# A change to a kernel

A Trainium2 kernel in Tile for eight cores. Each change is traced through the code before it is run; then its result is given, and at the end why.

## The inputs

From the reference program:

~~~python
kernel_name = 'mk_early_fusion_d1_tok_img1024_r4_a8685e'
~~~

The reference program's inputs, by name, type and shape, before any split over the cores:

~~~text
x: bfloat16 [8, 256, 64, 2]
txt: bfloat16 [8, 512, 256]
L0_tok_log_dt: bfloat16 [256]
L0_tok_inv_A_real: bfloat16 [256, 64]
L0_tok_A_imag: bfloat16 [256, 64]
L0_tok_B_ri: bfloat16 [256, 64, 2]
L0_attn_Wq: bfloat16 [256, 1024]
L0_attn_Wk: bfloat16 [256, 256]
L0_attn_Wv: bfloat16 [256, 256]
L0_attn_Wo: bfloat16 [1024, 256]
L0_ffn_Wr: bfloat16 [256, 8]
L0_ffn_br: bfloat16 [8]
L0_ffn_W1: bfloat16 [8, 256, 512]
L0_ffn_b1: bfloat16 [8, 512]
L0_ffn_W2: bfloat16 [8, 512, 256]
L0_ffn_b2: bfloat16 [8, 256]
~~~

## The kernel

This version passes the check below.

~~~python
import numpy as np
import concourse.bass as bass
import concourse.tile as tile
from concourse import mybir
F32 = mybir.dt.float32
F16 = mybir.dt.float16
BF16 = mybir.dt.bfloat16
ACT = mybir.ActivationFunctionType
ALU = mybir.AluOpType
GROUPS = [list(range(8))]
EPS = 1e-5
NTXT = 512
NTOK = 256
L = 768
def input_shard_spec():
    c = ("core_a", "core_b", "hbm")
    return {
        "x": (None, c, None, None),
        "txt": (c, None, None),
        "L0_tok_log_dt": (c,),
        "L0_tok_inv_A_real": (c, None),
        "L0_tok_A_imag": (c, None),
        "L0_tok_B_ri": (c, None, None),
    }
def rope_table():
    inv = 1.0 / 10000.0 ** (np.arange(0, 64, 2, dtype=np.float64) / 64)
    f = np.arange(L, dtype=np.float64)[None, :] * inv[:, None]
    cos, sin = np.cos(f), np.sin(f)
    c64 = np.concatenate([cos, cos], 0)
    s64 = np.concatenate([-sin, sin], 0)
    return np.stack([np.tile(c64, (2, 1)), np.tile(s64, (2, 1))], 1).astype(np.float16)
def kernel(tc, ins, outs):
    nc = tc.nc
    out = outs[0]
    PS = bass.MemoryType.PSUM
    pe, dve, act, pool = nc.tensor, nc.vector, nc.scalar, nc.gpsimd
    cs_d = nc.inline_tensor(rope_table(), name="rope_cs")
    idb_d = nc.inline_tensor(np.eye(128, dtype=np.float32), name="ident_f32")
    with (
        tc.tile_pool(name="w", bufs=1) as wp,
        tc.tile_pool(name="wk", bufs=2) as wk,
        tc.tile_pool(name="pp", bufs=1) as pp,
        tc.tile_pool(name="sh", bufs=1) as sh_pool,
        tc.tile_pool(name="ps_s", bufs=2, space=PS) as ps_s,
        tc.tile_pool(name="ps_o", bufs=2, space=PS) as ps_o,
        tc.tile_pool(name="ps_m", bufs=2, space=PS) as ps_m,
    ):
        txt_sb = wp.tile([128, 4, 256], BF16, name="txt_sb")
        nc.sync.dma_start(txt_sb[:], ins["txt"][0].rearrange("(t p) d -> p t d", p=128))
        idf = wp.tile([128, 128], F32, name="idf")
        nc.scalar.dma_start(idf[:], idb_d[:])
        wqk = wp.tile([128, 2, 1280], BF16, name="wqk")
        nc.sync.dma_start(wqk[:, :, 1024:1280], ins["L0_attn_Wk"][:, :].rearrange("(k p) n -> p k n", p=128))
        wq_src = ins["L0_attn_Wq"][:, :].rearrange("(k p) (a s g d) -> p k a s g d", p=128, a=2, s=2, g=4)
        wq_dst = wqk[:, :, 0:1024].rearrange("p k (a g s d) -> p k a g s d", a=2, g=4, s=2)
        for a in range(2):
            for s in range(2):
                for k in range(2):
                    nc.sync.dma_start(wq_dst[:, k, a, :, s, :], wq_src[:, k, a, s])
        a32 = wp.tile([32, 2, 64], BF16, name="a32")
        b32 = wp.tile([32, 64, 2], BF16, name="b32")
        ldt = wp.tile([32, 1], BF16, name="ldt")
        nc.scalar.dma_start(ldt[:], ins["L0_tok_log_dt"][:].unsqueeze(1))
        nc.scalar.dma_start(a32[:, 0, :], ins["L0_tok_inv_A_real"][:, :])
        nc.sync.dma_start(a32[:, 1, :], ins["L0_tok_A_imag"][:, :])
        nc.sync.dma_start(b32[:], ins["L0_tok_B_ri"][:, :, :])
        xs = wp.tile([128, 2, 64, 2], BF16, name="xs")
        nc.sync.dma_start(
            xs[:], ins["x"][:, :, :, :].rearrange("c h n r -> (c h) (n r)").rearrange("(t p) f -> p t f", p=128)
            .rearrange("p t (n r) -> p t n r", r=2)
        )
        cs = wp.tile([128, 2, L], F16, name="cs")
        nc.sync.dma_start(cs[:], cs_d[:, :, :])
        wv = wp.tile([128, 2, 256], BF16, name="wv")
        nc.sync.dma_start(wv[:], ins["L0_attn_Wv"][:, :].rearrange("(k p) n -> p k n", p=128))
        wo = wp.tile([128, 8, 256], BF16, name="wo")
        nc.sync.dma_start(wo[:], ins["L0_attn_Wo"][:, :].rearrange("(k p) n -> p k n", p=128))
        wr = wp.tile([128, 2, 8], BF16, name="wr")
        nc.sync.dma_start(wr[:], ins["L0_ffn_Wr"][:, :].rearrange("(k p) n -> p k n", p=128))
        br = wp.tile([128, 8], BF16, name="br")
        nc.sync.dma_start(br[:], ins["L0_ffn_br"][:].partition_broadcast(128))
        b1r = wp.tile([32, 128], BF16, name="b1r")
        nc.sync.dma_start(b1r[:], ins["L0_ffn_b1"][:, :].rearrange("e (f p) -> (e f) p", p=128))
        b2s = wp.tile([8, 256], BF16, name="b2s")
        nc.sync.dma_start(b2s[:], ins["L0_ffn_b2"][:, :])
        w1 = wp.tile([128, 8, 2, 512], BF16, name="w1")
        w2 = wp.tile([128, 8, 4, 256], BF16, name="w2")
        for e0 in (0, 4):
            nc.sync.dma_start(w1[:, e0:e0 + 4], ins["L0_ffn_W1"][e0:e0 + 4].rearrange("e (k p) n -> p e k n", p=128))
            nc.sync.dma_start(w2[:, e0:e0 + 4], ins["L0_ffn_W2"][e0:e0 + 4].rearrange("e (k p) n -> p e k n", p=128))
        idh = wp.tile([128, 128], F16, name="idh")
        dve.tensor_copy(idh[:], idf[:])
        idb = wp.tile([128, 128], BF16, name="idb")
        dve.tensor_copy(idb[:], idf[:])
        wsw = wp.tile([128, 2, 1280], BF16, name="wsw")
        for kt in range(2):
            src = wqk[:, kt, :].rearrange("p (h s d) -> p h s d", s=2, d=32)
            dst = wsw[:, kt, :].rearrange("p (h s d) -> p h s d", s=2, d=32)
            for s in range(2):
                dve.tensor_copy(dst[:, :, s, :], src[:, :, 1 - s, :])
        xnT = wp.tile([128, 2, L], F16, name="xnT")
        qT = wp.tile([128, 8, L], F16, name="qT")
        kT = wp.tile([128, 2, L], F16, name="kT")
        vt = wp.tile([128, 6, 4, 65], F16, name="vt")
        dve.memset(vt[:, :, :, 64:65], 1.0)
        xtok = wp.tile([128, 2, 256], F32, name="xtok")
        def resid(t):
            return xtok[:, t, :] if t < 2 else txt_sb[:, t - 2, :]
        def layer_norm(srcs, dst, tag):
            n = len(srcs)
            mv = wk.tile([128, n, 2], F32, name="mv" + tag, tag="mv" + tag)
            for i, s in enumerate(srcs):
                st = wk.tile([128, 6], F32, name="st" + tag, tag="st")
                dve.bn_stats(st[:], s)
                dve.bn_aggr(mv[:, i, :], st[:])
            r = wk.tile([128, n], F32, name="rs" + tag, tag="rs" + tag)
            ve = wk.tile([128, n], F32, name="ve" + tag, tag="ve" + tag)
            dve.tensor_scalar(ve[:], mv[:, :, 1], EPS, None, op0=ALU.add)
            act.activation(r[:], ve[:], ACT.Ln)
            act.activation(r[:], r[:], ACT.Exp, scale=-0.5)
            nb = wk.tile([128, n], F32, name="nb" + tag, tag="nb" + tag)
            dve.scalar_tensor_tensor(nb[:], mv[:, :, 0], -1.0, r[:], op0=ALU.mult, op1=ALU.mult)
            for i, s in enumerate(srcs):
                if i % 2 == 0:
                    act.activation(dst[:, i, :], s, ACT.Identity, scale=r[:, i:i + 1], bias=nb[:, i:i + 1])
                else:
                    dve.tensor_scalar(dst[:, i, :], s, r[:, i:i + 1], nb[:, i:i + 1], op0=ALU.mult, op1=ALU.add)
        def transpose_x(xn, n, dstT, c0):
            pt = ps_m.tile([128, 2, n, 128], F16, name="pt", tag="m")
            for i in range(n):
                for k in range(2):
                    pe.transpose(pt[:, k, i, :], xn[:, i, k * 128:(k + 1) * 128], idh[:])
            act.activation(dstT[:, 0, c0:c0 + 128 * n], pt[:, 0].rearrange("p a b -> p (a b)"), ACT.Copy)
            dve.tensor_copy(dstT[:, 1, c0:c0 + 128 * n], pt[:, 1].rearrange("p a b -> p (a b)"))
        def qk_cols(w, j):
            return lambda k: w[:, k, j * 128:(j + 1) * 128]
        def project(j, c0, n, dst, add_eng):
            ps = ps_s.tile([128, 2, 512], F32, name="ps_q", tag="s")
            for v, w in enumerate((wqk, wsw)):
                cols = qk_cols(w, j)
                for k in range(2):
                    pe.matmul(ps[:, v, 0:n], cols(k), xnT[:, k, c0:c0 + n], start=k == 0, stop=k == 1)
            t = wk.tile([128, 2, 512], F16, name="t_rope", tag="t_rope", bufs=3)
            dve.tensor_tensor(t[:, :, 0:n], ps[:, :, 0:n], cs[:, :, c0:c0 + n], op=ALU.mult)
            add_eng.tensor_tensor(dst, t[:, 0, 0:n], t[:, 1, 0:n], op=ALU.add)
        def project_v(t):
            ps = ps_m.tile([128, 256], F32, name="ps_v", tag="m")
            for k in range(2):
                pe.matmul(ps[:], xnT[:, k, t * 128:(t + 1) * 128], wv[:, k, :], start=k == 0, stop=k == 1)
            dve.tensor_copy(vt[:, t, :, 0:64], ps[:].rearrange("p (v d) -> p v d", v=4))
        def scores(j, kt, c0, n, p):
            ps = ps_s.tile([128, 2, 512], F32, name="ps_s", tag="s")
            kp = j // 4
            for s in range(2):
                pe.matmul(ps[:, s, 0:n], kT[64 * s:64 * s + 64, kp, kt * 128:(kt + 1) * 128],
                          qT[64 * s:64 * s + 64, j, c0:c0 + n], start=True, stop=True)
            act.activation(p[:, :, 0:n], ps[:, :, 0:n], ACT.Exp, scale=0.125)
        rinv = wp.tile([128, 6, 16], F32, name="rinv")
        on = wp.tile([128, 6, 16, 64], F16, name="on")
        def values(j, kts, ptiles, t0, nt):
            kp, g = divmod(j, 4)
            for s in range(2):
                head = 8 * kp + 4 * s + g
                po = ps_o.tile([128, 4, 65], F32, name="po", tag="o")
                for i, kt in enumerate(kts):
                    for q in range(nt):
                        pe.matmul(po[:, q, :], ptiles[kt][:, s, q * 128:(q + 1) * 128], vt[:, kt, 2 * kp + s, :],
                                  start=i == 0 and q == 0, stop=i == len(kts) - 1, skip_group_check=True)
                r = rinv[:, t0:t0 + nt, head]
                dve.reciprocal(r, po[:, 0:nt, 64])
                dve.tensor_tensor(on[:, t0:t0 + nt, head, :], po[:, 0:nt, 0:64],
                                  r.unsqueeze(2).to_broadcast([128, nt, 64]), op=ALU.mult)
        h2 = wp.tile([128, 6, 256], F32, name="h2")
        def out_proj(t):
            pt = ps_m.tile([128, 8, 128], F16, name="pt_o", tag="m")
            flat = on[:, t].rearrange("p h d -> p (h d)")
            for i in range(8):
                pe.transpose(pt[:, i, :], flat[:, i * 128:(i + 1) * 128], idh[:])
            oT = wk.tile([128, 8, 128], F16, name="oT", tag="oT")
            dve.tensor_copy(oT[:], pt[:])
            ph = ps_m.tile([128, 256], F32, name="ps_h", tag="m")
            for i in range(8):
                pe.matmul(ph[:], oT[:, i, :], wo[:, i, :], start=i == 0, stop=i == 7)
            dve.tensor_tensor(h2[:, t, :], ph[:], resid(t), op=ALU.add)
        xn_txt = wk.tile([128, 4, 256], F16, name="xn_txt", tag="xn")
        layer_norm([txt_sb[:, i, :] for i in range(4)], xn_txt, "a")
        transpose_x(xn_txt, 4, xnT, NTOK)
        project(8, NTOK, NTXT, kT[:, 0, NTOK:L], dve)
        project(0, NTOK, NTXT, qT[:, 0, NTOK:L], dve)
        pr = ps_o.tile([128, 5, 16], F32, name="pr", tag="o")
        for hh in range(2):
            idc = idb[0:32, hh * 16:hh * 16 + 16]
            o = slice(hh * 64, hh * 64 + 64)
            pe.matmul(pr[o, 0, :], ldt[:].to_broadcast([32, 64]), idc, start=True, stop=True)
            pe.matmul(pr[o, 1, :], a32[:, 0, :], idc, start=True, stop=True)
            pe.matmul(pr[o, 2, :], a32[:, 1, :], idc, start=True, stop=True)
            pe.matmul(pr[o, 3, :], b32[:, :, 0], idc, start=True, stop=True)
            pe.matmul(pr[o, 4, :], b32[:, :, 1], idc, start=True, stop=True)
        pc = ps_m.tile([128, 2, 2, 64], F32, name="pc", tag="m")
        idv = idb[:].rearrange("p (c h j) -> p c h j", c=4, h=2)
        for hh in range(2):
            for r in range(2):
                for t in range(2):
                    pe.matmul(pc[hh * 64:hh * 64 + 64, r, t, :], xs[:, t, :, r], idv[:, :, hh, :], start=True, stop=True)
        dea = wk.tile([128, 2, 16], F32, name="dea", bufs=1)
        act.activation(dea[:], pr[:, 0:2, :], ACT.Exp)
        z = wk.tile([128, 2, 16], F32, name="z", bufs=1)
        dve.scalar_tensor_tensor(z[:, 0, :], dea[:, 1, :], -0.5, dea[:, 0, :], op0=ALU.mult, op1=ALU.mult)
        dve.scalar_tensor_tensor(z[:, 1, :], pr[:, 2, :], 0.5, dea[:, 0, :], op0=ALU.mult, op1=ALU.mult)
        zz = wk.tile([128, 2, 16], F32, name="zz", bufs=1)
        dve.tensor_tensor(zz[:], z[:], z[:], op=ALU.mult)
        s2 = wk.tile([128, 4, 16], F32, name="s2", bufs=1)
        dve.tensor_tensor(s2[:, 0, :], zz[:, 0, :], zz[:, 1, :], op=ALU.add)
        dve.tensor_scalar(s2[:, 3, :], s2[:, 0, :], -1.0, 1.0, op0=ALU.mult, op1=ALU.add)
        dve.scalar_tensor_tensor(s2[:, 1, :], z[:, 0, :], -2.0, s2[:, 0, :], op0=ALU.mult, op1=ALU.add)
        dve.tensor_scalar(s2[:, 1, :], s2[:, 1, :], 1.0, None, op0=ALU.add)
        dve.reciprocal(s2[:, 2, :], s2[:, 1, :])
        W = sh_pool.tile([128, 2, 65, 16], F32, name="W", offset=0)
        dve.memset(W[:, 0, 0, :], 1.0)
        dve.memset(W[:, 1, 0, :], 0.0)
        dve.tensor_tensor(W[:, 0, 1, :], s2[:, 3, :], s2[:, 2, :], op=ALU.mult)
        dve.scalar_tensor_tensor(W[:, 1, 1, :], z[:, 1, :], 2.0, s2[:, 2, :], op0=ALU.mult, op1=ALU.mult)
        T = sh_pool.tile([128, 2, 32, 16], F32, name="cT", offset=12416)
        U = sh_pool.tile([128, 2, 32, 16], F32, name="cU", offset=16512)
        def cmul(dr, di, a, b, shape, tag):
            m = shape[2]
            ar = a.to_broadcast(shape)
            Tv, Uv = T[:, :, 0:m, :], U[:, :, 0:m, :]
            dve.tensor_tensor(Tv, ar, b[:, 0:1].to_broadcast(shape), op=ALU.mult)
            dve.tensor_tensor(Uv, ar, b[:, 1:2].to_broadcast(shape), op=ALU.mult)
            dve.tensor_tensor(dr, Tv[:, 0], Uv[:, 1], op=ALU.subtract)
            dve.tensor_tensor(di, Tv[:, 1], Uv[:, 0], op=ALU.add)
        m = 1
        while m < 64:
            cmul(W[:, 0, m + 1:2 * m + 1, :], W[:, 1, m + 1:2 * m + 1, :],
                 W[:, :, 1:m + 1, :], W[:, :, m:m + 1, :], [128, 2, m, 16], "w")
            m *= 2
        E = wk.tile([128, 2, 4, 16], F32, name="E", bufs=1)
        dve.tensor_copy(E[:, :, 0, :], W[:, :, 0, :])
        dve.tensor_copy(E[:, :, 1, :], W[:, :, 64, :])
        cmul(E[:, 0, 2:3, :], E[:, 1, 2:3, :], E[:, :, 1:2, :], E[:, :, 1:2, :], [128, 2, 1, 16], "e")
        cmul(E[:, 0, 3:4, :], E[:, 1, 3:4, :], E[:, :, 1:2, :], E[:, :, 2:3, :], [128, 2, 1, 16], "e")
        Bs = wk.tile([128, 2, 1, 16], F32, name="Bs", bufs=1)
        dve.tensor_copy(Bs[:, :, 0, :], pr[:, 3:5, :])
        BE = wk.tile([128, 2, 4, 16], F32, name="BE", bufs=1)
        cmul(BE[:, 0], BE[:, 1], E[:], Bs[:], [128, 2, 4, 16], "b")
        C = wk.tile([128, 2, 8, 16], F32, name="C", bufs=1)
        act.activation(C[:], pc[:].rearrange("p r t (c j) -> p r (t c) j", j=16), ACT.Copy)
        G16 = sh_pool.tile([128, 2, 16, 4, 8], F16, name="G16", offset=20608)
        W16 = sh_pool.tile([128, 2, 16, 64], F16, name="W16", offset=8320)
        for r in range(2):
            act.activation(W16[:, r].rearrange("p j a -> p a j"), W[:, r, 0:64, :], ACT.Copy)
        for b in range(4):
            sh = [128, 2, 8, 16]
            Tv, Uv = T[:, :, 0:8, :], U[:, :, 0:8, :]
            dve.tensor_tensor(Tv, C[:], BE[:, 0:1, b:b + 1, :].to_broadcast(sh), op=ALU.mult)
            dve.tensor_tensor(Uv, C[:], BE[:, 1:2, b:b + 1, :].to_broadcast(sh), op=ALU.mult)
            gr = G16[:, 0, :, b, :].rearrange("p j c -> p c j")
            gi = G16[:, 1, :, b, :].rearrange("p j c -> p c j")
            dve.tensor_tensor(gr, Tv[:, 0], Uv[:, 1], op=ALU.subtract)
            dve.scalar_tensor_tensor(gi, Tv[:, 1], -1.0, Uv[:, 0], op0=ALU.mult, op1=ALU.subtract)
        snd = wp.tile([128, 8, 2, 32], F32, name="snd")
        rcv = wp.tile([128, 8, 2, 32], F32, name="rcv")
        kps = [ps_o.tile([128, 16, 2, 8], F32, name="kps%d" % hh, tag="o") for hh in range(2)]
        for j in range(16):
            for bh in range(2):
                for r in range(2):
                    for hh in range(2):
                        h = slice(hh * 64, hh * 64 + 64)
                        rhs = G16[h, r, j].rearrange("p (k b) c -> p k b c", b=2)[:, :, bh, :]
                        pe.matmul(kps[hh][bh * 64:bh * 64 + 64, j], W16[h, r, j, :], rhs, start=r == 0, stop=r == 1)
        for hh in range(2):
            act.activation(snd[:, :, :, hh * 16:hh * 16 + 16].rearrange("p c k j -> p j k c"), kps[hh][:], ACT.Copy, scale=2.0)
        with tc.collective(replica_groups=GROUPS, shared_outs=[rcv[:]], sems=1) as cc:
            inc = cc.remote_dma_broadcast_einops(
                rcv[:].rearrange("p c k h -> p c (k h)"), snd[:].rearrange("p c k h -> p c (k h)"),
                remote_sem=cc.sems[0], rearrange="R P S F -> S P R F")
            cc.wait_inc(cc.sems[0], inc, acquire=[rcv[:]])
        NP1 = 4
        P = {}
        TXTK = [2, 3, 4, 5]
        def p_tile(j, kt):
            return pp.tile([128, 2, 512], BF16, name="p_%d_%d" % (j, kt), tag="p", bufs=21)
        def first_phase(j):
            if j:
                project(j, NTOK, NTXT, qT[:, j, NTOK:L], pool)
            for kt in TXTK:
                P[j, kt] = p_tile(j, kt)
                scores(j, kt, NTOK, NTXT, P[j, kt])
        for t in range(2, 6):
            project_v(t)
        for j in range(NP1):
            first_phase(j)
        project(9, NTOK, NTXT, kT[:, 1, NTOK:L], dve)
        pt = ps_o.tile([128, 2, 256], F32, name="pt_tok", tag="o")
        rcl = wp.tile([128, 2, 8, 32], F32, name="rcl")
        dve.tensor_copy(rcl[:].rearrange("p k c h -> p c k h"), rcv[:])
        for t in range(2):
            for k in range(2):
                pe.transpose(pt[:, t, k * 128:(k + 1) * 128],
                             rcl[:, k, 4 * t:4 * t + 4, :].rearrange("p c h -> p (c h)"), idf[:])
        dve.tensor_copy(xtok[:], pt[:])
        xn_tok = wk.tile([128, 2, 256], F16, name="xn_tok", tag="xn")
        layer_norm([xtok[:, i, :] for i in range(2)], xn_tok, "b")
        transpose_x(xn_tok, 2, xnT, 0)
        for kp in range(2):
            project(8 + kp, 0, NTOK, kT[:, kp, 0:NTOK], dve)
        for t in range(2):
            project_v(t)
        def finish_pair(j):
            for kt in (0, 1):
                P[j, kt] = p_tile(j, kt)
                scores(j, kt, NTOK, NTXT, P[j, kt])
            values(j, TXTK + [0, 1], {kt: P[j, kt] for kt in range(6)}, 2, 4)
        for j in range(8):
            if j >= NP1:
                first_phase(j)
            else:
                pass
            finish_pair(j)
            project(j, 0, NTOK, qT[:, j, 0:NTOK], pool)
        def image_pair(j):
            pts = {}
            for kt in range(0, 6, 2):
                p = pp.tile([128, 2, 2, 256], BF16, name="pb", tag="p", bufs=21)
                ps = ps_s.tile([128, 2, 2, 256], F32, name="ps_b", tag="s")
                kp = j // 4
                for i in range(2):
                    for s in range(2):
                        pe.matmul(ps[:, s, i, :], kT[64 * s:64 * s + 64, kp, (kt + i) * 128:(kt + i + 1) * 128],
                                  qT[64 * s:64 * s + 64, j, 0:256], start=True, stop=True)
                act.activation(p[:], ps[:], ACT.Exp, scale=0.125)
                pts[kt] = p[:, :, 0, :]
                pts[kt + 1] = p[:, :, 1, :]
            values(j, list(range(6)), pts, 0, 2)
        pb1 = ps_m.tile([128, 32], F32, name="pb1", tag="m")
        pe.matmul(pb1[:], b1r[:], idb[0:32, 0:32], start=True, stop=True)
        b1T = wp.tile([128, 8, 4], F32, name="b1T")
        dve.tensor_copy(b1T[:].rearrange("p e f -> p (e f)"), pb1[:])
        x2T = wp.tile([128, 2, L], F16, name="x2T")
        gate = wp.tile([128, 6, 8], F32, name="gate")
        acc = h2
        def router(t0, nt):
            xn = wk.tile([128, 4, 256], F16, name="xn2", tag="xn2")
            layer_norm([h2[:, t0 + i, :] for i in range(nt)], xn, "c%d" % nt)
            transpose_x(xn, nt, x2T, t0 * 128)
            pl = ps_m.tile([128, 4, 8], F32, name="pl", tag="m")
            lg = wk.tile([128, 4, 8], F32, name="lg", tag="lg")
            m8 = wk.tile([128, 4, 8], F32, name="m8", tag="m8")
            for i in range(nt):
                for k in range(2):
                    pe.matmul(pl[:, i, :], x2T[:, k, (t0 + i) * 128:(t0 + i + 1) * 128], wr[:, k, :], start=k == 0, stop=k == 1)
            dve.tensor_tensor(lg[:, 0:nt], pl[:, 0:nt], br[:].unsqueeze(1).to_broadcast([128, nt, 8]), op=ALU.add)
            for i in range(nt):
                dve.max(m8[:, i, :], lg[:, i, :])
            sh = [128, nt, 8]
            keep = wk.tile([128, 4, 8], F32, name="keep", tag="keep")
            ex = wk.tile([128, 4, 8], F32, name="ex", tag="ex")
            dve.tensor_tensor(keep[:, 0:nt], lg[:, 0:nt], m8[:, 0:nt, 1:2].to_broadcast(sh), op=ALU.is_ge)
            dve.tensor_tensor(ex[:, 0:nt], lg[:, 0:nt], m8[:, 0:nt, 0:1].to_broadcast(sh), op=ALU.subtract)
            act.activation(ex[:, 0:nt], ex[:, 0:nt], ACT.Exp)
            dve.tensor_tensor(ex[:, 0:nt], ex[:, 0:nt], keep[:, 0:nt], op=ALU.mult)
            sm = wk.tile([128, 4], F32, name="sm", tag="sm")
            dve.reduce_sum(sm[:, 0:nt], ex[:, 0:nt], axis=mybir.AxisListType.X)
            dve.reciprocal(sm[:, 0:nt], sm[:, 0:nt])
            dve.tensor_tensor(gate[:, t0:t0 + nt, :], ex[:, 0:nt], sm[:, 0:nt].unsqueeze(2).to_broadcast(sh), op=ALU.mult)
            g16 = wk.tile([128, 4, 8], F16, name="g16", tag="g16")
            dve.tensor_copy(g16[:, 0:nt], gate[:, t0:t0 + nt, :])
            pg = ps_m.tile([8, 4, 128], F16, name="pg", tag="m")
            for i in range(nt):
                pe.transpose(pg[:, i, :], g16[:, i, :], idh[:])
            gT = wk.tile([8, 4, 128], F16, name="gT", tag="gT")
            dve.tensor_copy(gT[:, 0:nt], pg[:, 0:nt])
            for i in range(0, nt, 2):
                pa = ps_m.tile([128, 2, 256], F32, name="pa", tag="m")
                for q in range(2):
                    pe.matmul(pa[:, q, :], gT[:, i + q, :], b2s[:], start=True, stop=True)
                dve.tensor_tensor(acc[:, t0 + i:t0 + i + 2, :], pa[:], h2[:, t0 + i:t0 + i + 2, :], op=ALU.add)
        res = wp.tile([128, 6, 256], BF16, name="res")
        def experts(t0, nt):
            n = nt * 128
            for e in range(8):
                hT = wk.tile([128, 4, 512], F16, name="hT", tag="hT", bufs=2)
                for f in range(4):
                    ph = ps_m.tile([128, 512], F32, name="ph", tag="m")
                    for k in range(2):
                        pe.matmul(ph[:, 0:n], w1[:, e, k, f * 128:(f + 1) * 128], x2T[:, k, t0 * 128:t0 * 128 + n], start=k == 0, stop=k == 1)
                    dve.tensor_scalar(hT[:, f, 0:n], ph[:, 0:n], b1T[:, e, f:f + 1], 0.0, op0=ALU.add, op1=ALU.max)
                for i in range(0, nt, 2):
                    py = ps_o.tile([128, 2, 256], F32, name="py", tag="o")
                    for q in range(2):
                        for f in range(4):
                            pe.matmul(py[:, q, :], hT[:, f, (i + q) * 128:(i + q + 1) * 128], w2[:, e, f, :], start=f == 0, stop=f == 3)
                    for q in range(2):
                        t = t0 + i + q
                        dst = acc[:, t, :] if e < 7 else res[:, t, :]
                        dve.scalar_tensor_tensor(dst, py[:, q, :], gate[:, t, e:e + 1], acc[:, t, :], op0=ALU.mult, op1=ALU.add)
        land = [sh_pool.tile([128, 8, 512], BF16, name="land%d" % i, offset=8192 * i) for i in range(3)]
        def send(i):
            src = res[:, 2 * i:2 * i + 2, :].rearrange("p t d -> p (t d)")
            with tc.collective(replica_groups=GROUPS, shared_outs=[land[i][:]], sems=1) as cc:
                inc = cc.remote_dma_broadcast_einops(land[i][:], src, remote_sem=cc.sems[0], repeat="R p f -> S p R f")
                cc.wait_inc(cc.sems[0], inc, acquire=[land[i][:]])
            for q in range(2):
                t = 2 * i + q
                nc.sync.dma_start(out[:, t * 128:(t + 1) * 128, :].rearrange("c p d -> p c d"),
                                  land[i][:, :, q * 256:(q + 1) * 256])
        for t in range(2, 6):
            out_proj(t)
        router(2, 4)
        for j in range(8):
            image_pair(j)
        experts(2, 4)
        send(1)
        send(2)
        for t in range(2):
            out_proj(t)
        router(0, 2)
        experts(0, 2)
        send(0)
~~~

## The check

Each version is built for the chip and then run in the instruction-level simulator with its race detector on. The run must end, and the outputs must be finite and agree with the reference within bounds. A version can fail by a data race, a semaphore race, a deadlock, NaN or inf, wrong values, a read of memory that it has not written, or a refusal by the build. The simulator fills memory that was never written with NaN and refuses most reads of bytes that still belong to an earlier tile. Tile gives a tile its slot at its first write; tiles of one tag take their slots in the order in which the code first writes them, while other ready work may be reordered; a deadlock over slots is found when the kernel is built.

## Change 1, to the kernel above

~~~diff
--- before.py
+++ after.py
@@ -45,6 +45,7 @@
         tc.tile_pool(name="ps_o", bufs=2, space=PS) as ps_o,
         tc.tile_pool(name="ps_m", bufs=2, space=PS) as ps_m,
     ):
+        act.preload_act_table_set("natural_log_exp_and_others")
         txt_sb = wp.tile([128, 4, 256], BF16, name="txt_sb")
         nc.sync.dma_start(txt_sb[:], ins["txt"][0].rearrange("(t p) d -> p t d", p=128))
         idf = wp.tile([128, 128], F32, name="idf")
@@ -53,51 +54,48 @@
         nc.sync.dma_start(wqk[:, :, 1024:1280], ins["L0_attn_Wk"][:, :].rearrange("(k p) n -> p k n", p=128))
         wq_src = ins["L0_attn_Wq"][:, :].rearrange("(k p) (a s g d) -> p k a s g d", p=128, a=2, s=2, g=4)
         wq_dst = wqk[:, :, 0:1024].rearrange("p k (a g s d) -> p k a g s d", a=2, g=4, s=2)
-        for a in range(2):
+        def load_wq(a):
             for s in range(2):
                 for k in range(2):
                     nc.sync.dma_start(wq_dst[:, k, a, :, s, :], wq_src[:, k, a, s])
+        load_wq(0)
         a32 = wp.tile([32, 2, 64], BF16, name="a32")
         b32 = wp.tile([32, 64, 2], BF16, name="b32")
         ldt = wp.tile([32, 1], BF16, name="ldt")
         nc.scalar.dma_start(ldt[:], ins["L0_tok_log_dt"][:].unsqueeze(1))
         nc.scalar.dma_start(a32[:, 0, :], ins["L0_tok_inv_A_real"][:, :])
         nc.sync.dma_start(a32[:, 1, :], ins["L0_tok_A_imag"][:, :])
+        cs = wp.tile([128, 2, L], F16, name="cs")
+        nc.sync.dma_start(cs[:], cs_d[:, :, :])
         nc.sync.dma_start(b32[:], ins["L0_tok_B_ri"][:, :, :])
         xs = wp.tile([128, 2, 64, 2], BF16, name="xs")
         nc.sync.dma_start(
             xs[:], ins["x"][:, :, :, :].rearrange("c h n r -> (c h) (n r)").rearrange("(t p) f -> p t f", p=128)
             .rearrange("p t (n r) -> p t n r", r=2)
         )
-        cs = wp.tile([128, 2, L], F16, name="cs")
-        nc.sync.dma_start(cs[:], cs_d[:, :, :])
         wv = wp.tile([128, 2, 256], BF16, name="wv")
         nc.sync.dma_start(wv[:], ins["L0_attn_Wv"][:, :].rearrange("(k p) n -> p k n", p=128))
+        load_wq(1)
         wo = wp.tile([128, 8, 256], BF16, name="wo")
-        nc.sync.dma_start(wo[:], ins["L0_attn_Wo"][:, :].rearrange("(k p) n -> p k n", p=128))
         wr = wp.tile([128, 2, 8], BF16, name="wr")
-        nc.sync.dma_start(wr[:], ins["L0_ffn_Wr"][:, :].rearrange("(k p) n -> p k n", p=128))
         br = wp.tile([128, 8], BF16, name="br")
-        nc.sync.dma_start(br[:], ins["L0_ffn_br"][:].partition_broadcast(128))
         b1r = wp.tile([32, 128], BF16, name="b1r")
-        nc.sync.dma_start(b1r[:], ins["L0_ffn_b1"][:, :].rearrange("e (f p) -> (e f) p", p=128))
         b2s = wp.tile([8, 256], BF16, name="b2s")
-        nc.sync.dma_start(b2s[:], ins["L0_ffn_b2"][:, :])
         w1 = wp.tile([128, 8, 2, 512], BF16, name="w1")
         w2 = wp.tile([128, 8, 4, 256], BF16, name="w2")
-        for e0 in (0, 4):
-            nc.sync.dma_start(w1[:, e0:e0 + 4], ins["L0_ffn_W1"][e0:e0 + 4].rearrange("e (k p) n -> p e k n", p=128))
-            nc.sync.dma_start(w2[:, e0:e0 + 4], ins["L0_ffn_W2"][e0:e0 + 4].rearrange("e (k p) n -> p e k n", p=128))
+        def late_loads():
+            nc.sync.dma_start(wo[:], ins["L0_attn_Wo"][:, :].rearrange("(k p) n -> p k n", p=128))
+            nc.sync.dma_start(wr[:], ins["L0_ffn_Wr"][:, :].rearrange("(k p) n -> p k n", p=128))
+            nc.sync.dma_start(br[:], ins["L0_ffn_br"][:].partition_broadcast(128))
+            nc.sync.dma_start(b1r[:], ins["L0_ffn_b1"][:, :].rearrange("e (f p) -> (e f) p", p=128))
+            nc.sync.dma_start(b2s[:], ins["L0_ffn_b2"][:, :])
+        def load_experts(e, n):
+            nc.sync.dma_start(w1[:, e:e + n], ins["L0_ffn_W1"][e:e + n].rearrange("e (k p) n -> p e k n", p=128))
+            nc.sync.dma_start(w2[:, e:e + n], ins["L0_ffn_W2"][e:e + n].rearrange("e (k p) n -> p e k n", p=128))
         idh = wp.tile([128, 128], F16, name="idh")
         dve.tensor_copy(idh[:], idf[:])
         idb = wp.tile([128, 128], BF16, name="idb")
         dve.tensor_copy(idb[:], idf[:])
-        wsw = wp.tile([128, 2, 1280], BF16, name="wsw")
-        for kt in range(2):
-            src = wqk[:, kt, :].rearrange("p (h s d) -> p h s d", s=2, d=32)
-            dst = wsw[:, kt, :].rearrange("p (h s d) -> p h s d", s=2, d=32)
-            for s in range(2):
-                dve.tensor_copy(dst[:, :, s, :], src[:, :, 1 - s, :])
         xnT = wp.tile([128, 2, L], F16, name="xnT")
         qT = wp.tile([128, 8, L], F16, name="qT")
         kT = wp.tile([128, 2, L], F16, name="kT")
@@ -132,44 +130,59 @@
                     pe.transpose(pt[:, k, i, :], xn[:, i, k * 128:(k + 1) * 128], idh[:])
             act.activation(dstT[:, 0, c0:c0 + 128 * n], pt[:, 0].rearrange("p a b -> p (a b)"), ACT.Copy)
             dve.tensor_copy(dstT[:, 1, c0:c0 + 128 * n], pt[:, 1].rearrange("p a b -> p (a b)"))
-        def qk_cols(w, j):
-            return lambda k: w[:, k, j * 128:(j + 1) * 128]
-        def project(j, c0, n, dst, add_eng):
-            ps = ps_s.tile([128, 2, 512], F32, name="ps_q", tag="s")
-            for v, w in enumerate((wqk, wsw)):
-                cols = qk_cols(w, j)
+        def project(cols, dst, add_eng):
+            n = cols[0][2]
+            m = len(cols)
+            ps = ps_m.tile([128, m, n], F32, name="ps_q", tag="m")
+            for i, (j, c0, _) in enumerate(cols):
                 for k in range(2):
-                    pe.matmul(ps[:, v, 0:n], cols(k), xnT[:, k, c0:c0 + n], start=k == 0, stop=k == 1)
-            t = wk.tile([128, 2, 512], F16, name="t_rope", tag="t_rope", bufs=3)
-            dve.tensor_tensor(t[:, :, 0:n], ps[:, :, 0:n], cs[:, :, c0:c0 + n], op=ALU.mult)
-            add_eng.tensor_tensor(dst, t[:, 0, 0:n], t[:, 1, 0:n], op=ALU.add)
+                    pe.matmul(ps[:, i, :], wqk[:, k, j * 128:(j + 1) * 128], xnT[:, k, c0:c0 + n],
+                              start=k == 0, stop=k == 1)
+            c0 = cols[0][1]
+            q16 = wk.tile([128, m, n], F16, name="q16", tag="q16", bufs=3)
+            act.activation(q16[:], ps[:], ACT.Copy)
+            qs = wk.tile([128, m, n], F16, name="qs", tag="qs", bufs=3)
+            for o in range(4):
+                last = nc.sync.dma_start(qs[32 * o:32 * o + 32], q16[32 * (o ^ 1):32 * (o ^ 1) + 32])
+            sh = [128, m, n]
+            t = wk.tile([128, m, n], F16, name="t_rope", tag="t_rope", bufs=2)
+            dve.tensor_tensor(t[:], q16[:], cs[:, 0:1, c0:c0 + n].to_broadcast(sh), op=ALU.mult)
+            u = wk.tile([128, m, n], F16, name="u_rope", tag="u_rope", bufs=2)
+            dve.tensor_tensor(u[:], qs[:], cs[:, 1:2, c0:c0 + n].to_broadcast(sh), op=ALU.mult)
+            add_eng.tensor_tensor(dst, t[:], u[:], op=ALU.add)
+            return last
         def project_v(t):
             ps = ps_m.tile([128, 256], F32, name="ps_v", tag="m")
             for k in range(2):
                 pe.matmul(ps[:], xnT[:, k, t * 128:(t + 1) * 128], wv[:, k, :], start=k == 0, stop=k == 1)
             dve.tensor_copy(vt[:, t, :, 0:64], ps[:].rearrange("p (v d) -> p v d", v=4))
-        def scores(j, kt, c0, n, p):
-            ps = ps_s.tile([128, 2, 512], F32, name="ps_s", tag="s")
+        def scores(j, kt, c0):
+            p = pp.tile([128, 2, 2, 256], BF16, name="p", tag="p", bufs=22)
+            ps = ps_s.tile([128, 2, 2, 256], F32, name="ps_s", tag="s")
             kp = j // 4
-            for s in range(2):
-                pe.matmul(ps[:, s, 0:n], kT[64 * s:64 * s + 64, kp, kt * 128:(kt + 1) * 128],
-                          qT[64 * s:64 * s + 64, j, c0:c0 + n], start=True, stop=True)
-            act.activation(p[:, :, 0:n], ps[:, :, 0:n], ACT.Exp, scale=0.125)
+            for i in range(2):
+                for s in range(2):
+                    pe.matmul(ps[:, s, i, :], kT[64 * s:64 * s + 64, kp, (kt + i) * 128:(kt + i + 1) * 128],
+                              qT[64 * s:64 * s + 64, j, c0:c0 + 256], start=True, stop=True)
+            act.activation(p[:], ps[:], ACT.Exp, scale=0.125)
+            return p
         rinv = wp.tile([128, 6, 16], F32, name="rinv")
         on = wp.tile([128, 6, 16, 64], F16, name="on")
-        def values(j, kts, ptiles, t0, nt):
+        def values(j, pt, t0):
             kp, g = divmod(j, 4)
-            for s in range(2):
-                head = 8 * kp + 4 * s + g
-                po = ps_o.tile([128, 4, 65], F32, name="po", tag="o")
-                for i, kt in enumerate(kts):
-                    for q in range(nt):
-                        pe.matmul(po[:, q, :], ptiles[kt][:, s, q * 128:(q + 1) * 128], vt[:, kt, 2 * kp + s, :],
-                                  start=i == 0 and q == 0, stop=i == len(kts) - 1, skip_group_check=True)
-                r = rinv[:, t0:t0 + nt, head]
-                dve.reciprocal(r, po[:, 0:nt, 64])
-                dve.tensor_tensor(on[:, t0:t0 + nt, head, :], po[:, 0:nt, 0:64],
-                                  r.unsqueeze(2).to_broadcast([128, nt, 64]), op=ALU.mult)
+            po = ps_o.tile([128, 2, 2, 65], F32, name="po", tag="o")
+            first = True
+            for i, kt in enumerate((2, 4, 0)):
+                for d in range(2):
+                    for s in range(2):
+                        for q in range(2):
+                            pe.matmul(po[:, s, q, :], pt[kt][:, s, d, q * 128:(q + 1) * 128], vt[:, kt + d, 2 * kp + s, :],
+                                      start=first, stop=i == 2 and d == 1, skip_group_check=True)
+                            first = False
+            hv = rinv[:, t0:t0 + 2, 8 * kp:8 * kp + 8].rearrange("p t (s g) -> p s t g", g=4)[:, :, :, g]
+            dve.reciprocal(hv, po[:, :, :, 64])
+            ov = on[:, t0:t0 + 2, 8 * kp:8 * kp + 8, :].rearrange("p t (s g) d -> p s t g d", g=4)[:, :, :, g, :]
+            dve.tensor_tensor(ov, po[:, :, :, 0:64], hv.unsqueeze(3).to_broadcast([128, 2, 2, 64]), op=ALU.mult)
         h2 = wp.tile([128, 6, 256], F32, name="h2")
         def out_proj(t):
             pt = ps_m.tile([128, 8, 128], F16, name="pt_o", tag="m")
@@ -185,8 +198,12 @@
         xn_txt = wk.tile([128, 4, 256], F16, name="xn_txt", tag="xn")
         layer_norm([txt_sb[:, i, :] for i in range(4)], xn_txt, "a")
         transpose_x(xn_txt, 4, xnT, NTOK)
-        project(8, NTOK, NTXT, kT[:, 0, NTOK:L], dve)
-        project(0, NTOK, NTXT, qT[:, 0, NTOK:L], dve)
+        def project_k_txt(kp, eng):
+            project([(8 + kp, NTOK, NTXT)], kT[:, kp:kp + 1, NTOK:L], eng)
+        def project_q(j, c0, eng):
+            return project([(j, c0, 256), (j + 1, c0, 256)], qT[:, j:j + 2, c0:c0 + 256], eng)
+        project_k_txt(0, dve)
+        project_q(0, 256, dve)
         pr = ps_o.tile([128, 5, 16], F32, name="pr", tag="o")
         for hh in range(2):
             idc = idb[0:32, hh * 16:hh * 16 + 16]
@@ -276,67 +293,11 @@
                 rcv[:].rearrange("p c k h -> p c (k h)"), snd[:].rearrange("p c k h -> p c (k h)"),
                 remote_sem=cc.sems[0], rearrange="R P S F -> S P R F")
             cc.wait_inc(cc.sems[0], inc, acquire=[rcv[:]])
-        NP1 = 4
-        P = {}
-        TXTK = [2, 3, 4, 5]
-        def p_tile(j, kt):
-            return pp.tile([128, 2, 512], BF16, name="p_%d_%d" % (j, kt), tag="p", bufs=21)
-        def first_phase(j):
-            if j:
-                project(j, NTOK, NTXT, qT[:, j, NTOK:L], pool)
-            for kt in TXTK:
-                P[j, kt] = p_tile(j, kt)
-                scores(j, kt, NTOK, NTXT, P[j, kt])
-        for t in range(2, 6):
-            project_v(t)
-        for j in range(NP1):
-            first_phase(j)
-        project(9, NTOK, NTXT, kT[:, 1, NTOK:L], dve)
-        pt = ps_o.tile([128, 2, 256], F32, name="pt_tok", tag="o")
-        rcl = wp.tile([128, 2, 8, 32], F32, name="rcl")
-        dve.tensor_copy(rcl[:].rearrange("p k c h -> p c k h"), rcv[:])
-        for t in range(2):
-            for k in range(2):
-                pe.transpose(pt[:, t, k * 128:(k + 1) * 128],
-                             rcl[:, k, 4 * t:4 * t + 4, :].rearrange("p c h -> p (c h)"), idf[:])
-        dve.tensor_copy(xtok[:], pt[:])
-        xn_tok = wk.tile([128, 2, 256], F16, name="xn_tok", tag="xn")
-        layer_norm([xtok[:, i, :] for i in range(2)], xn_tok, "b")
-        transpose_x(xn_tok, 2, xnT, 0)
-        for kp in range(2):
-            project(8 + kp, 0, NTOK, kT[:, kp, 0:NTOK], dve)
-        for t in range(2):
-            project_v(t)
-        def finish_pair(j):
-            for kt in (0, 1):
-                P[j, kt] = p_tile(j, kt)
-                scores(j, kt, NTOK, NTXT, P[j, kt])
-            values(j, TXTK + [0, 1], {kt: P[j, kt] for kt in range(6)}, 2, 4)
-        for j in range(8):
-            if j >= NP1:
-                first_phase(j)
-            else:
-                pass
-            finish_pair(j)
-            project(j, 0, NTOK, qT[:, j, 0:NTOK], pool)
-        def image_pair(j):
-            pts = {}
-            for kt in range(0, 6, 2):
-                p = pp.tile([128, 2, 2, 256], BF16, name="pb", tag="p", bufs=21)
-                ps = ps_s.tile([128, 2, 2, 256], F32, name="ps_b", tag="s")
-                kp = j // 4
-                for i in range(2):
-                    for s in range(2):
-                        pe.matmul(ps[:, s, i, :], kT[64 * s:64 * s + 64, kp, (kt + i) * 128:(kt + i + 1) * 128],
-                                  qT[64 * s:64 * s + 64, j, 0:256], start=True, stop=True)
-                act.activation(p[:], ps[:], ACT.Exp, scale=0.125)
-                pts[kt] = p[:, :, 0, :]
-                pts[kt + 1] = p[:, :, 1, :]
-            values(j, list(range(6)), pts, 0, 2)
-        pb1 = ps_m.tile([128, 32], F32, name="pb1", tag="m")
-        pe.matmul(pb1[:], b1r[:], idb[0:32, 0:32], start=True, stop=True)
         b1T = wp.tile([128, 8, 4], F32, name="b1T")
-        dve.tensor_copy(b1T[:].rearrange("p e f -> p (e f)"), pb1[:])
+        def ffn_setup():
+            pb1 = ps_m.tile([128, 32], F32, name="pb1", tag="m")
+            pe.matmul(pb1[:], b1r[:], idb[0:32, 0:32], start=True, stop=True)
+            dve.tensor_copy(b1T[:].rearrange("p e f -> p (e f)"), pb1[:])
         x2T = wp.tile([128, 2, L], F16, name="x2T")
         gate = wp.tile([128, 6, 8], F32, name="gate")
         acc = h2
@@ -377,24 +338,40 @@
                     pe.matmul(pa[:, q, :], gT[:, i + q, :], b2s[:], start=True, stop=True)
                 dve.tensor_tensor(acc[:, t0 + i:t0 + i + 2, :], pa[:], h2[:, t0 + i:t0 + i + 2, :], op=ALU.add)
         res = wp.tile([128, 6, 256], BF16, name="res")
-        def experts(t0, nt):
-            n = nt * 128
-            for e in range(8):
-                hT = wk.tile([128, 4, 512], F16, name="hT", tag="hT", bufs=2)
+        def expert_in(e, t0, hT, engs):
+            for f2 in range(0, 4, 2):
+                ph = ps_m.tile([128, 2, 256], F32, name="ph", tag="m")
+                for f in range(2):
+                    for k in range(2):
+                        pe.matmul(ph[:, f, :], w1[:, e, k, (f2 + f) * 128:(f2 + f + 1) * 128],
+                                  x2T[:, k, t0 * 128:t0 * 128 + 256], start=k == 0, stop=k == 1)
+                for f in range(2):
+                    b = b1T[:, e, f2 + f:f2 + f + 1]
+                    if engs[f2 + f] is act:
+                        act.activation(hT[:, f2 + f, :], ph[:, f, :], ACT.Relu, bias=b)
+                    else:
+                        dve.tensor_scalar(hT[:, f2 + f, :], ph[:, f, :], b, 0.0, op0=ALU.add, op1=ALU.max)
+        def expert_out(e, t0, hT):
+            py = ps_m.tile([128, 2, 256], F32, name="py", tag="m")
+            for q in range(2):
                 for f in range(4):
-                    ph = ps_m.tile([128, 512], F32, name="ph", tag="m")
-                    for k in range(2):
-                        pe.matmul(ph[:, 0:n], w1[:, e, k, f * 128:(f + 1) * 128], x2T[:, k, t0 * 128:t0 * 128 + n], start=k == 0, stop=k == 1)
-                    dve.tensor_scalar(hT[:, f, 0:n], ph[:, 0:n], b1T[:, e, f:f + 1], 0.0, op0=ALU.add, op1=ALU.max)
-                for i in range(0, nt, 2):
-                    py = ps_o.tile([128, 2, 256], F32, name="py", tag="o")
-                    for q in range(2):
-                        for f in range(4):
-                            pe.matmul(py[:, q, :], hT[:, f, (i + q) * 128:(i + q + 1) * 128], w2[:, e, f, :], start=f == 0, stop=f == 3)
-                    for q in range(2):
-                        t = t0 + i + q
-                        dst = acc[:, t, :] if e < 7 else res[:, t, :]
-                        dve.scalar_tensor_tensor(dst, py[:, q, :], gate[:, t, e:e + 1], acc[:, t, :], op0=ALU.mult, op1=ALU.add)
+                    pe.matmul(py[:, q, :], hT[:, f, q * 128:(q + 1) * 128], w2[:, e, f, :], start=f == 0, stop=f == 3)
+            for q in range(2):
+                t = t0 + q
+                dst = acc[:, t, :] if e < 7 else res[:, t, :]
+                dve.scalar_tensor_tensor(dst, py[:, q, :], gate[:, t, e:e + 1], acc[:, t, :], op0=ALU.mult, op1=ALU.add)
+        def ffn_steps(t0, engs):
+            steps = [lambda: out_proj(t0), lambda: out_proj(t0 + 1), lambda: router(t0, 2)]
+            tiles = {}
+            def step(e):
+                if e < 8:
+                    tiles[e] = wk.tile([128, 4, 256], BF16, name="hT", tag="hT", bufs=3)
+                    expert_in(e, t0, tiles[e], engs)
+                if e:
+                    expert_out(e - 1, t0, tiles[e - 1])
+            steps += [lambda e=e: step(e) for e in range(9)]
+            steps.append(lambda: send(t0 // 2))
+            return steps
         land = [sh_pool.tile([128, 8, 512], BF16, name="land%d" % i, offset=8192 * i) for i in range(3)]
         def send(i):
             src = res[:, 2 * i:2 * i + 2, :].rearrange("p t d -> p (t d)")
@@ -405,16 +382,69 @@
                 t = 2 * i + q
                 nc.sync.dma_start(out[:, t * 128:(t + 1) * 128, :].rearrange("c p d -> p c d"),
                                   land[i][:, :, q * 256:(q + 1) * 256])
-        for t in range(2, 6):
-            out_proj(t)
-        router(2, 4)
-        for j in range(8):
-            image_pair(j)
-        experts(2, 4)
-        send(1)
-        send(2)
-        for t in range(2):
-            out_proj(t)
-        router(0, 2)
-        experts(0, 2)
-        send(0)
+        def weave(units, steps):
+            done = 0
+            for i, u in enumerate(units):
+                u()
+                want = len(steps) * (i + 1) // len(units)
+                while done < want:
+                    steps[done]()
+                    done += 1
+        def image_tokens():
+            pt = ps_m.tile([128, 2, 256], F32, name="pt_tok", tag="m")
+            rcl = wp.tile([128, 2, 8, 32], F32, name="rcl")
+            dve.tensor_copy(rcl[:].rearrange("p k c h -> p c k h"), rcv[:])
+            for t in range(2):
+                for k in range(2):
+                    pe.transpose(pt[:, t, k * 128:(k + 1) * 128],
+                                 rcl[:, k, 4 * t:4 * t + 4, :].rearrange("p c h -> p (c h)"), idf[:])
+            dve.tensor_copy(xtok[:], pt[:])
+            xn_tok = wk.tile([128, 2, 256], F16, name="xn_tok", tag="xn")
+            layer_norm([xtok[:, i, :] for i in range(2)], xn_tok, "b")
+            transpose_x(xn_tok, 2, xnT, 0)
+            project([(8, 0, 256), (9, 0, 256)], kT[:, 0:2, 0:256], dve)
+            for t in range(2):
+                project_v(t)
+        def block(t0, steps, steps2=None):
+            c0 = t0 * 128
+            P = {}
+            def unit(j, kt):
+                P[j, kt] = scores(j, kt, c0)
+            def value(j):
+                values(j, {kt: P[j, kt] for kt in (0, 2, 4)}, t0)
+            if steps2 is None:
+                units = []
+                for j in range(8):
+                    for kt in (2, 4, 0):
+                        def u(j=j, kt=kt):
+                            unit(j, kt)
+                            if kt == 2 and j:
+                                value(j - 1)
+                        units.append(u)
+                weave(units, steps)
+            else:
+                weave([lambda j=j, kt=kt: unit(j, kt) for j in range(8) for kt in (2, 4)], steps)
+                def u2(j):
+                    unit(j, 0)
+                    if j:
+                        value(j - 1)
+                weave([lambda j=j: u2(j) for j in range(8)], steps2)
+            value(7)
+        first = [lambda: project_q(2, 256, dve), lambda: project_k_txt(1, dve), lambda: project_q(4, 256, dve)]
+        first += [lambda t=t: project_v(t) for t in range(2, 6)]
+        def q6():
+            sp = project_q(6, 256, dve)
+            with tc.issue_after(sp.ins):
+                late_loads()
+                for e in range(0, 8, 2):
+                    load_experts(e, 2)
+        first += [q6, image_tokens]
+        second = [lambda j=j: project_q(j, 512, pool) for j in range(0, 8, 2)]
+        block(2, first, second)
+        weave_b = ffn_steps(2, [act, dve, dve, dve])
+        weave_b[3:3] = [lambda j=j: project_q(j, 0, pool) for j in range(0, 8, 2)]
+        ffn_setup()
+        block(4, weave_b)
+        block(0, ffn_steps(4, [act, dve, dve, dve]))
+        for f in ffn_steps(0, [act, dve, act, dve]):
+            f()
~~~

### Trace

1. The diff in order, no judgement.
   - An activation table set is preloaded.
   - The Wq load is split into `load_wq(0)` and `load_wq(1)`; `cs` moves up. The `wo`/`wr`/`br`/`b1r`/`b2s` and expert loads become `late_loads` and `load_experts`. `wsw` goes.
   - `project` now takes a list of columns, uses tag "m", and makes the swapped half `qs` by four SBUF DMAs from `q16`.
   - `scores` makes its own `p` (tag "p", bufs 22) for two key tiles and 256 queries.
   - `values` covers two heads by two query tiles in one `po`.
   - `project_k_txt` and `project_q` replace the direct calls; only `project_k_txt(0)` and `project_q(0, 256)` come before the loops.
   - Old phases are removed and `ffn_setup` becomes a function. `expert_in`, `expert_out` and `ffn_steps` replace `experts`.
   - `weave`, `image_tokens`, `block` and the lists `first`, `second`, `weave_b` set the new code order.

2. PSUM. Does the new shape set still fit 8 banks? "s" is [2,2,256] F32 = 4096 bytes, 2 banks, times 2 = 4. "o": `po` is 2·2·65·4 = 1040 bytes and `kps` 1024 bytes, 1 bank times 2 = 2. "m": `ps_q` is 1·512·4 or 2·256·4 = 2048 bytes, 1 bank times 2 = 2. The total is 8.

3. SBUF growth. `wsw` removes 5120 bytes. `t_rope` was 3·2048 = 6144; the new q16, qs, t and u take 3072+3072+2048+2048 = 10240. "hT" goes from 8192 to 3·2048 = 6144. "p" gains 2048. Net is −1024 bytes, so space does not grow.

4. Rope rewrite. Is the swap the same? `qs[32 * o:32 * o + 32]` takes `q16[32 * (o ^ 1):...]`: rows 0–31 get 32–63, and rows 64–95 get 96–127. The removed `wsw` exchanged the two 32-column halves of each 64, which lands on the same output rows. The sine row `cs[:, 1:2, ...]` multiplies it as before. Destinations [128,2,256] and [128,1,512] match `t` and `u`. The pool add reads only SBUF. The arithmetic holds.

5. `values` accumulation. Only the first of 24 matmuls carries `start=first`. The Trainium skill's PSUM page says such a matmul clears the bits of the whole bank in the quadrants it writes, and that a later flagless matmul overwrites where the bit is clear. With 128 output partitions all four quadrants are cleared; (s,q) = (0,1), (1,0), (1,1) first overwrite, then add. `hv` is [128, s, t], matching `po[:, :, :, 64]`; `ov` is [128,2,2,64]. Heads 8kp+4s+g agree with the old formula.

6. Slots of tag "p". In `block(2)` the first weave makes 16 tiles. `u2(0)` makes the 17th and `u2(1)` the 18th, then `value(0)` ends three. The peak follows as 18, 16, 17, 15, ..., under 22.

7. Late loads. `q6` writes the loads of `wo`, `w1`, `w2` and the rest inside `block(2)`. Their first readers are `ffn_setup` and `out_proj` in `block(4)`, later in the code, so those bytes have a writer.

8. Moved writers of `qT`. Who writes qT[:, j, 256:512] before each score unit in `block(2)`? The units are `for j in range(8) for kt in (2, 4)`, so unit i has j = i // 2; there are 16. `first` has 9 steps: 0 q2, 1 k_txt1, 2 q4, 3 v2, 4 v3, 5 v4, 6 v5, 7 q6, 8 image_tokens. In `weave`, `u()` runs first, and then steps run up to `want = len(steps) * (i + 1) // len(units)` = 9(i+1)//16.
   - i=0: want 0. i=1: 18//16 = 1, q2 runs. i=3: 36//16 = 2, k_txt1 runs. i=5: 54//16 = 3, q4 runs.
   - j=2 starts at i=4, after q2: closed. j=4 starts at i=8, after q4 and k_txt1: closed.
   - i=7: 72//16 = 4, v2. i=8: 81//16 = 5, v3. i=10: 99//16 = 6, v4. i=12: 117//16 = 7, v5. i=13: 126//16 = 7, nothing. i=14: 135//16 = 8, q6. i=15: 144//16 = 9, image_tokens.

9. Where does j=6 start? At i=12, kt=2. At that moment 6 steps are done (want at i=11 is 108//16 = 6), so neither v5 nor q6 has been written. The unit emits `qT[64 * s:64 * s + 64, j, c0:c0 + 256]` with j=6, c0=256. The only line that writes qT[:, 6:8, 256:512] is `project_q(6, 256, dve)` in `q6`, emitted after unit 14. Units 12 and 13 (j=6) and unit 14 (j=7, kt=2) all precede it; only unit 15 follows.

10. Could scheduling save it? Tile derives dependencies from code order: the score matmul read is recorded before the later write, so the write is made to wait on the read. No earlier writer of these bytes exists: `project_q(0)`, `(2)` and `(4)` at 256 cover j=0..5; the 512 and 0 column calls come later and touch other columns. `qT` is a tile of the bufs=1 pool with no memset. The read therefore finds bytes the kernel never wrote on every schedule, and those bytes are NaN in the simulator.

11. The remaining order. `second` runs 4 steps over 8 units, all qT 512:768 before `block(4)`. `weave_b` has 13+4 = 17 steps over 24 units, with project_q at column 0 placed at 3..6, complete before `block(0)`. `u2(j)` reads kT 0:256 and vt 0, 1, written by `image_tokens` at i=15, before `second` begins. These close.

12. Expert split. `ph` is read by ACT and DVE in one bank; Tile serializes a same-bank pair of two engines within a tile. hT tiles e and e−1 are live in 3 slots. Closed.

13. Weighing. One fault stands and is certain: the weave places j=6 and part of j=7 score reads ahead of the projection that writes them. No race arises, because the write is ordered after the read. The forecast is a stop on reading unwritten qT bytes, with NaN from the fill as the nearby alternative description of the same fault.

Verdict before the run: it reads memory that it has not written, or goes out of bounds (chance of passing: 3 in 100).

### Result

The version read memory that it had not written, or went out of bounds.

~~~text
concourse.bass_interp.WorkerFailure: Worker process crashed during simulation: 1 (exit code 1), 2 (exit code 1), 3 (exit code 1), 4 (exit code 1), 5 (exit code 1), 6 (exit code 1), 7 (exit code 1), 8 (exit code 1)
Worker 1 raised RuntimeError: Attempt to read data for sbuf tensor qT_155 (id: 25) accessed memory that's uninitialized
(The other workers' errors are in this exception's `raised`, and on stderr.)
~~~

## Trying a fix

Step 9 found this: the message's `qT_155` is the tile whose columns 256:512 for j=6 and 7 only `project_q(6, 256, dve)` writes, after units 12 to 14. A repair must write `q6` before unit 12; moving it ahead of the `project_v` steps suffices.

~~~diff
--- before.py
+++ after.py
@@ -432,5 +432,4 @@
             value(7)
         first = [lambda: project_q(2, 256, dve), lambda: project_k_txt(1, dve), lambda: project_q(4, 256, dve)]
-        first += [lambda t=t: project_v(t) for t in range(2, 6)]
         def q6():
             sp = project_q(6, 256, dve)
@@ -439,5 +438,7 @@
                 for e in range(0, 8, 2):
                     load_experts(e, 2)
-        first += [q6, image_tokens]
+        first += [q6]
+        first += [lambda t=t: project_v(t) for t in range(2, 6)]
+        first += [image_tokens]
         second = [lambda j=j: project_q(j, 512, pool) for j in range(0, 8, 2)]
         block(2, first, second)
~~~

`q6` becomes step 3 of 9 and runs after unit 7, where 9·8//16 = 4, so all score units of j=6 and 7 follow their writer. The four `project_v` steps end after unit 14, still before `u2(1)` calls the first `value(0)`. No tile is added. The late loads are written earlier, still before their readers. The risk left is a second fault past the old stop; the other orders close, so a pass is likely. Chance of passing: 88 in 100.

The patched version passed the check.

The run confirms that the reads of `qT` now have their writer and that no second fault stops the check; the patched version was not run on a chip. The patch cures the fault and gives up only the placing of `q6` and its late loads behind four `project_v` steps. "A repair must write `q6` before unit 12" is too strong: `project_q(6, 256, dve)` alone could move, and the loads could stay.

## Why change 1 failed

The deciding rule, that a read needs an earlier writer in code order, comes from the code and the message. Before the change, `first_phase(j)` called `project` for its own j just before its scores, and j=0 was projected ahead of the loop, so no step count could part the two.

A chip (not run) would be harmed: for query columns 256 to 511, the scores of j=6 against key tiles 2 to 5 and of j=7 against key tiles 2 and 3 would come from whatever SBUF held.

The trace in hindsight. The forecast was right. Steps 8 to 10 decided it, and recounted, every want value in step 8 holds.

Step 6 is false where it says "The peak follows as 18, 16, 17, 15": after 18 tiles `value(0)` frees three, leaving 15, then 16, then 13. The peak of 18, under 22, stands. The net in step 3 leaves out the four `c4` tags of `layer_norm`, which go as well because `router` is now called only with nt=2; space falls slightly more than it says, and its conclusion stands.

The first result settles the read of `qT`. The patched version, which changes only the order in `first`, also settles under the check the doubts closed about the rope swap, the single-start `values` and the space.

To carry over. When a change emits producers and consumers from two lists interleaved by a proportional formula, compute the unit after which each producer step runs and compare it with the first unit that reads its output.
